# A change to a kernel

A Trainium2 kernel in raw Bass. Each change is traced through the code before it is run; then its result is given, and at the end why.

## The inputs

From the reference program:

~~~python
kernel_name = 'mk_xattn_ffn_d1_seqx_r8_0a059a'
~~~

The reference program's inputs, by name, type and shape:

~~~text
x: float32 [4, 256, 256]
ctx_1024: float32 [4, 256, 128]
L0_xattn_in_proj_w: float32 [256, 128]
L0_xattn_conv_w: float32 [256, 4]
L0_xattn_conv_b: float32 [256]
L0_xattn_x_proj_w: float32 [40, 256]
L0_xattn_dt_proj_w: float32 [256, 8]
L0_xattn_dt_proj_b: float32 [256]
L0_xattn_A_log: float32 [256, 16]
L0_xattn_D: float32 [256]
L0_ffn_Wg: float32 [256, 8]
L0_ffn_w1: float32 [8, 256, 1024]
L0_ffn_w2: float32 [8, 1024, 256]
~~~

## The kernel

This version passes the check below. Parts that the changes do not touch are left out, as marked.

~~~python
from contextlib import ExitStack
import numpy as np
import concourse.bass as bass
from concourse import mybir
F32 = mybir.dt.float32
F32R = mybir.dt.float32r
BF16 = mybir.dt.bfloat16
U32 = mybir.dt.uint32
ALU = mybir.AluOpType
ACT = mybir.ActivationFunctionType
AX = mybir.AxisListType
P = 128
B, L, DM = 4, 256, 256
DC = 128
DI, DS, TAPS, DR = 256, 16, 4, 8
EC = DI // P
T = B * L
TILES = T // P
BT = L // P
NE, TOPK, DFF = 8, 2, 1024
CAP = (5 * T * TOPK // NE + 3) // 4
SLOTS = NE * CAP
ET = (CAP + P - 1) // P
# ... lines 24 to 26 left out
ROW = DM + 2
DROPPED = 8192.0
EPS = 1e-5
CB, DSK, CONVW, ALOG = 0, 1, 2, 2 + TAPS
# ... lines 31 to 33 left out
CIOTA = CDST + TILES
# ... lines 35 to 41 left out
PAIRS = DS // 2
STEPS = B * PAIRS
# ... lines 44 to 50 left out
YBANK, CBANK, BBANK, WBANK, DABANK = 0, 1, 2, 3, 4
V0BANK = DABANK + 2
XBANK = [CBANK] + [BBANK] * (B - 1)
TOPAT, PLACEAT, PICKAT, SLOTAT = 2 * BT * NE, 4 * BT * NE, 6 * BT * NE, 10 * BT * NE
FAR = 8192.0
HALVED = (0, 1, 3, 9, 17) + tuple(PAIRS * b + p for b in range(1, B) for p in (0, 5)) + (28, 30, 31)
# ... lines 57 to 63 stand in the diff
    return range(b * BT, (b + 1) * BT)
def tiles_of(b):
    return slice(b * BT, (b + 1) * BT)
def build(nc, x, ctx_t, inproj_t, xproj_t, dt_small, conv_w, chan, wg, w1, w2, consts, slot_numbers, sel,
# ... lines 68 to 70 left out
    with ExitStack() as ctx:
        def alloc(stack, name, shape, dt=F32):
            return stack.enter_context(nc.sbuf_tensor(name, shape, dt))
        def sb(name, shape, dt=F32):
            return alloc(ctx, name, shape, dt)
# ... lines 76 to 78 left out
        x1 = sb("x1", [P, TILES, DM])
        wgs = sb("wgs", [P, KC, NE])
        w1raw = sb("w1raw", [P, KC, DFF])
        w2raw = sb("w2raw", [P, FC, DM])
        w1hi = sb("w1hi", [P, KC, DFF], F32R)
        w1lo = sb("w1lo", [P, KC, DFF], F32R)
        anegs = sb("anegs", [P, EC, DS])
        tri = sb("tri", [P, P], BF16)
        ones = sb("ones", [P, P], BF16)
        onesf = sb("onesf", [P, P])
        fill = sb("fill", [P, ROW])
        nhalf = sb("nhalf", [P, TILES])
        stats = sb("stats", [P, TILES, 6])
        mvz = sb("mvz", [P, TILES, 2])
        mvx = sb("mvx", [P, TILES, 2])
        vz = sb("vz", [P, TILES])
        rz = sb("rz", [P, TILES])
        pmz = sb("pmz", [P, TILES])
        nmz = sb("nmz", [P, TILES])
        vx = sb("vx", [P, TILES])
        rx = sb("rx", [P, TILES])
        nrx = sb("nrx", [P, TILES])
        nmx = sb("nmx", [P, TILES])
        pmx = sb("pmx", [P, BT])
        top = sb("top", [P, TILES, NE])
        etop = sb("etop", [P, TILES, NE])
        rsum = sb("rsum", [P, TILES])
        oh = sb("oh", [P, TILES, TOPK, NE], BF16)
        over = sb("over", [P, BT, NE])
        ntop = sb("ntop", [P, TILES])
        none0 = sb("none0", [P, BT])
        key = sb("key", [P, BT])
        sloti = sb("sloti", [P, TILES, TOPK], U32)
# ... lines 112 to 114 left out
        xrow = sb("xrow", [P, TILES, TOPK, ROW])
# ... lines 116 to 149 left out
        w2hi = sb("w2hi", [P, FC, DM], F32R)
        w2lo = sb("w2lo", [P, FC, DM], F32R)
# ... lines 152 to 156 left out
        eo = sb("eo", [P, ET, DM])
        so_far = sb("so_far", [P, ET, DM])
        ps = ctx.enter_context(nc.psum_tensor("ps", [P, 8, 2 * L], F32))
        y = ps[:, YBANK, :].rearrange("p (t e) -> p t e", e=DI)
        def by_chunk(bank):
            return ps[:, bank, :].rearrange("p (c t) -> p c t", c=EC)
        def places(b):
            bank = DABANK if b == B - 1 else BBANK
            return ps[:, bank, 0:BT * NE].rearrange("p (t e) -> p t e", e=NE)
        def decays(r):
# ... lines 167 to 173 stand in the diff
            "b_psum b_done c_psum da_done half_done scan_done dbu_done first_dbu mult_half mult_done ysum_done "
            "gate_done x1_done ln_var ln_eps ln_rstd ln_neg ln_scale xn_done xt_psum xt_done lg_psum top_bias top_exp "
            "oh_done pos_psum row_done rowhi_done rowlo_done gates_done slots_done scattered0 scattered1 takes_done numbers_in meta_in "
# ... lines 177 to 180 left out
        def _(sp):
            sp.dma_start(ctxs[:, cols(0)], ctx_t[:, cols(0)]).then_inc(s["ctx_in0"], 16)
            sp.dma_start(xps[:], xproj_t).then_inc(s["xps_in"], 16)
            sp.dma_start(xnat[:, tiles_of(0), :], x[:, tiles_of(0), :]).then_inc(s["x_in0"], 16)
# ... lines 185 to 188 left out
            sp.dma_start(xnat[:, BT:TILES, :], x[:, BT:TILES, :]).then_inc(s["x_in"], 16)
            sp.dma_start(numbers[:], slot_numbers).then_inc(s["numbers_in"], 16)
            sp.dma_start(dtb[:], dt_small[0:1, 2 * DI:3 * DI].to_broadcast([P, DI])).then_inc(s["dtb_in"], 16)
# ... lines 192 to 206 left out
            sp.dma_start(xe_dram.rearrange("(t p) r -> p t r", p=P),
                         fill[:, None, :].to_broadcast([P, SLOTS // P, ROW])).then_inc(s["xe_filled"], 16)
# ... lines 209 to 221 left out
            sp.wait_ge(s["scattered0"], 16 * (B - 1) * BT * TOPK)
# ... lines 223 to 229 left out
            for e in range(1, NE):
                if e == 1:
                    sp.wait_ge(s["xet_psum"], KC)
                    sp.wait_ge(s["scattered1"], 16 * BT * TOPK)
                    rows_in(1)
                    sp.dma_start(meta0[:, 0:2, :], xe_dram[0:2 * P, DM:ROW].rearrange("(t p) r -> p t r", p=P)
                                 ).then_inc(s["meta_in"], 16)
                    sp.dma_start(meta0[0:EROWS[2], 2, :], xe_dram[2 * P:CAP, DM:ROW]
# ... lines 238 to 248 left out
            sp.wait_ge(s["res_out"], 16 * NE * ET)
        @block.gpsimd
        def _(pool):
            nc.gpsimd.memset(onesf[:], 1.0).then_inc(s["ones_made"], 1)
            nc.gpsimd.memset(ones[:], 1.0)
            nc.gpsimd.memset(nhalf[:], -0.5)
            nc.gpsimd.memset(fill[:, 0:DM + 1], 0.0)
            nc.gpsimd.memset(fill[:, DM + 1:ROW], DROPPED).then_inc(s["fill_made"], 1)
            def z_rstd(n, tiles):
                pool.wait_ge(s["z_stats"], n)
                nc.gpsimd.tensor_scalar(vz[:, tiles], mvz[:, tiles, 1], EPS, None, ALU.add).then_inc(s["z_var"], 1)
                pool.wait_ge(s["z_var"], n)
                nc.gpsimd.tensor_tensor(rz[:, tiles], vz[:, tiles], nhalf[:, tiles], ALU.pow
                                        ).then_inc(s["z_rstd"], 1)
                pool.wait_ge(s["z_rstd"], n)
                nc.gpsimd.tensor_tensor(pmz[:, tiles], mvz[:, tiles, 0], rz[:, tiles], ALU.mult
                                        ).then_inc(s["z_mean"], 1)
                pool.wait_ge(s["z_mean"], n)
                nc.gpsimd.tensor_scalar(nmz[:, tiles], pmz[:, tiles], -1.0, None, ALU.mult
                                        ).then_inc(s["z_scale"], 1)
            pool.wait_ge(s["inp_in"], 16)
            pool.wait_ge(s["cw_in"], 16)
            nc.gpsimd.tensor_tensor(cwb[:], cwb[:], inps[:, None, :].to_broadcast([P, TAPS, DI]), ALU.mult
                                    ).then_inc(s["cw_done"], 1)
            pool.wait_ge(s["a_exp"], 1)
            nc.gpsimd.tensor_scalar(anegs[:], anegs[:], -1.0, None, ALU.mult).then_inc(s["a_neg"], 1)
            pool.wait_ge(s["small_in"], 32)
            z_rstd(1, tiles_of(0))
            nc.gpsimd.tensor_copy(tri[:], cst[:, CTRI:CTRI + P])
            nc.gpsimd.tensor_copy(xrow[:, :, :, DM + 1], cst[:, CDST:CDST + TILES, None].to_broadcast([P, TILES, TOPK])
                                  ).then_inc(s["const_done"], 1)
# ... lines 280 to 292 left out
            def softplus_d(b):
                pool.wait_ge(s["sp_exp"], b + 1)
                nc.gpsimd.tensor_scalar(spd, spe, 1.0, -1.0, ALU.add, ALU.add).then_inc(s["sp_d"], 1)
# ... lines 296 to 299 left out
            def softplus_delta(b):
                pool.wait_ge(s["sp_ln"], b + 1)
                pool.wait_ge(s["sp_w"], b + 1)
                nc.gpsimd.tensor_tensor(delta[:, :, cols(b)], spl, spt, ALU.add).then_inc(s["delta_done"], EC)
            def delta_u(b):
                pool.wait_ge(s["delta_done"], EC * (b + 1))
                nc.gpsimd.tensor_tensor(du[:, :, cols(b)], delta[:, :, cols(b)], u[:, :, cols(b)], ALU.mult
                                        ).then_inc(s["du_done"], 1)
            def add_x(b):
                pool.wait_ge(s["gate_done"], b + 1)
                nc.gpsimd.tensor_tensor(x1[:, tiles_of(b), :], x1[:, tiles_of(b), :], xnat[:, tiles_of(b), :], ALU.add
                                        ).then_inc(s["x1_done"], 1)
            def row_rstd(b):
                pool.wait_ge(s["ln_var"], b + 1)
                nc.gpsimd.tensor_scalar(vx[:, tiles_of(b)], mvx[:, tiles_of(b), 1], EPS, None, ALU.add
                                        ).then_inc(s["ln_eps"], 1)
# ... lines 316 to 321 stand in the diff
                pool.wait_ge(s["slots_done"], b + 1)
                pool.wait_ge(s["xn_done"], j + 1)
                for k in range(TOPK):
                    nc.gpsimd.indirect_dma_start(
                        xe_dram, bass.IndirectOffsetOnAxis(ap=sloti[:, j, k:k + 1], axis=0),
                        xrow[:, j, k, :], None, bounds_check=SLOTS - 1, oob_is_err=False
                    ).then_inc(s["scattered0"], 16)
            for j in range(1, STEPS):
# ... lines 330 to 334 left out
                if b >= 0 and b + 1 < B:
                    if p == 3:
                        softplus_d(b + 1)
                        if b == 0:
                            z_rstd(2, slice(BT, TILES))
                        softplus_w(b + 1)
                    if p == 4:
                        softplus_delta(b + 1)
                        delta_u(b + 1)
# ... lines 344 to 350 stand in the diff
            for m in range(WP // 2):
                fs = slice(m * FP * P, (m + 1) * FP * P)
# ... lines 353 to 358 stand in the diff
            nc.gpsimd.tensor_tensor(rx[:, tiles_of(B - 1)], vx[:, tiles_of(B - 1)], nhalf[:, tiles_of(B - 1)], ALU.pow
                                    ).then_inc(s["ln_rstd"], 1)
            pool.wait_ge(s["ln_rstd"], B)
            pool.wait_ge(s["mean_neg"], 1)
            nc.gpsimd.tensor_tensor(nmx[:, tiles_of(B - 1)], pmx[:], rx[:, tiles_of(B - 1)], ALU.mult
                                    ).then_inc(s["ln_scale"], 1)
            nc.gpsimd.tensor_scalar(nrx[:, tiles_of(B - 1)], rx[:, tiles_of(B - 1)], -1.0, None, ALU.mult
                                    ).then_inc(s["ln_neg"], 1)
            pool.wait_ge(s["ln_neg"], B)
            pool.wait_ge(s["oh_done"], B)
# ... lines 369 to 378 stand in the diff
                for t in range(BT):
                    j = (B - 1) * BT + t
# ... lines 381 to 384 left out
                    nc.gpsimd.indirect_dma_start(
                        xe_dram, bass.IndirectOffsetOnAxis(ap=sloti[:, j, k:k + 1], axis=0),
                        xrow[:, j, k, :], None, bounds_check=SLOTS - 1, oob_is_err=False
# ... lines 388 to 425 left out
        def _(act):
            act.dma_start(inps[:], inproj_t).then_inc(s["inp_in"], 16)
            act.dma_start(ch[:], chan).then_inc(s["ch_in"], 16)
            act.dma_start(dts[:], dt_small).then_inc(s["dts_in"], 16)
            act.dma_start(cwb[:], conv_w[None, :, :].to_broadcast([P, TAPS, DI])).then_inc(s["cw_in"], 16)
# ... lines 431 to 437 left out
            def u_silu(b, bank):
                act.wait_ge(s["conv_psum"], b)
                for c in range(EC):
                    nc.scalar.activation(u[:, c, cols(b)], by_chunk(bank)[:, c, :], ACT.Silu,
                                         bias=ch[:, c, CB:CB + 1]).then_inc(s["u_done"], 1)
            def hi_rows(b):
                nc.scalar.activation(stack[:, cols(b)], ps[0:XPC, XBANK[b], 0:L], ACT.Copy).then_inc(s["hi_done"], 1)
            def b_rows(b):
# ... lines 446 to 448 left out
                nc.scalar.activation(brow[0:DS, :], ps[0:DS, XBANK[b], 0:L], ACT.Copy).then_inc(s["brow_done"], 1)
            def decay_exps(b, bank):
                act.wait_ge(s["v_psum"], b + 1)
                if b:
                    act.wait_ge(s["delta_done"], EC * b)
                    nc.scalar.activation(spe, by_chunk(bank), ACT.Abs).then_inc(s["sp_abs"], 1)
# ... lines 455 to 459 left out
                nc.scalar.activation(spe, spe, ACT.Exp, scale=-1.0).then_inc(s["sp_exp"], 1)
# ... lines 461 to 463 left out
            def z_turned(b):
                act.wait_ge(s["zt_psum"], b + 1)
                nc.scalar.activation(zst[:, tiles_of(b), :], ps[:, WBANK, :].rearrange("p (j d) -> p j d", j=BT),
                                     ACT.Copy).then_inc(s["zt_done"], 1)
# ... lines 468 to 486 left out
            def x1_turned(b):
# ... lines 488 to 490 left out
                nc.scalar.activation(xnt[:], by_chunk(BBANK), ACT.Copy).then_inc(s["xt_done"], 1)
            def normalise(j):
                act.wait_ge(s["ln_scale"], j // BT + 1)
                nc.scalar.activation(xrow[:, j, :, 0:DM],
                                     x1[:, j:j + 1, :].to_broadcast([P, TOPK, DM]), ACT.Identity,
                                     bias=nmx[:, j:j + 1], scale=rx[:, j:j + 1]).then_inc(s["xn_done"], 1)
            def row_scales(b):
                act.wait_ge(s["ln_rstd"], b + 1)
                nc.scalar.activation(nrx[:, tiles_of(b)], rx[:, tiles_of(b)], ACT.Copy, scale=-1.0
                                     ).then_inc(s["ln_neg"], 1)
                act.wait_ge(s["ln_neg"], b + 1)
                for j in range(b * BT, (b + 1) * BT):
                    ins = nc.scalar.activation(nmx[:, j:j + 1], mvx[:, j, 0:1], ACT.Copy, scale=nrx[:, j:j + 1])
                ins.then_inc(s["ln_scale"], 1)
            def top_exp(b):
                if b < B - 1:
                    act.wait_ge(s["oh_done"], b + 1)
                    for j in range(b * BT, (b + 1) * BT):
                        ins = nc.scalar.activation(ntop[:, j:j + 1], top[:, j, 0:1], ACT.Copy, scale=nrx[:, j:j + 1])
                    ins.then_inc(s["top_bias"], 1)
# ... lines 511 to 525 stand in the diff
                act.wait_ge(s["h_psum"], FC * e)
                nc.scalar.activation(w1hi[:, :, fs], w1raw[:, :, fs], ACT.Copy
                                     ).then_inc(s["w1hi_done"], 1)
            def split_w2(e, m):
# ... lines 530 to 532 left out
                nc.scalar.activation(w2hi[:, fs, :], w2raw[:, fs, :], ACT.Copy).then_inc(s["w2hi_done"], 1)
            act.wait_ge(s["wdt_psum"], 1)
            nc.scalar.activation(wdt[:], ps[:, YBANK, :].rearrange("p (k d) -> p k d", k=EC), ACT.Copy
                                 ).then_inc(s["wdt_done"], 1)
            act.wait_ge(s["ch_in"], 16)
            for c in range(EC):
                act.wait_ge(s["cv_done"], c + 1)
                nc.scalar.activation(u[:, c, cols(0)], conv0[:, c, :], ACT.Silu, bias=ch[:, c, CB:CB + 1]
                                     ).then_inc(s["u_done"], 1)
# ... lines 542 to 545 left out
            nc.scalar.activation(sels[:], brow[0:XPC, 0:BC], ACT.Copy).then_inc(s["sel_done"], 1)
# ... lines 547 to 555 left out
            def skip_rows(b):
                act.wait_ge(s["u_done"], EC * (b + 1))
                if b:
                    act.wait_ge(s["opened"], b)
                for c in range(EC):
                    ins = nc.scalar.activation(skip[:, c, :], u[:, c, cols(b)], ACT.Copy,
                                               scale=ch[:, c, DSK:DSK + 1])
                ins.then_inc(s["skip_done"], 1)
# ... lines 564 to 569 left out
            for g in range(STEPS):
                b, p = divmod(g, PAIRS)
                if g + 2 < STEPS:
# ... lines 573 to 576 left out
                if b == 0 and p == 6:
                    silu_pieces(2, WBANK, range(BT, 2 * BT + 1), 2)
                if b == 1 and p == 6:
                    silu_pieces(3, WBANK, range(2 * BT + 1, TILES), 2)
                if nb < B and p == 5:
                    skip_rows(nb)
                if nb < B:
# ... lines 584 to 586 left out
                    if p == 2:
                        decay_exps(nb, WBANK)
                        logs(nb)
                if b >= 1:
                    if p == (2 if b == B - 1 else 3):
                        x1_turned(b - 1)
                    if p == (3 if b == B - 1 else 5):
                        row_scales(b - 1)
                        for j in range((b - 1) * BT, b * BT):
# ... lines 596 to 603 stand in the diff
                if b == B - 1 and p in (5, 6):
                    for m in range(WP // 2):
                        split_w2(0, m + (WP // 2 if p == 6 else 0))
# ... lines 607 to 610 left out
            for t in range(BT):
                j = (B - 1) * BT + t
                nc.scalar.activation(xrow[:, j, 0, 0:DM], x1[:, j, :], ACT.Identity,
                                     bias=nmx[:, j:j + 1], scale=rx[:, j:j + 1]).then_inc(s["row_done"], 1)
                act.wait_ge(s["row_done"], t + 1)
                nc.scalar.activation(rowhi[:, t, :], xrow[:, j, 0, 0:DM], ACT.Copy
                                     ).then_inc(s["rowhi_done"], 1)
            top_exp(B - 1)
            def second_row(j):
                nc.scalar.activation(xrow[:, j, 1, 0:DM], x1[:, j, :], ACT.Identity,
                                     bias=nmx[:, j:j + 1], scale=rx[:, j:j + 1]).then_inc(s["xn_done"], 1)
            def rows_hi(e):
                act.wait_ge(s["xet_psum"], e + KC)
                nc.scalar.activation(xthi[:, :, bass.ds(e * CAP, CAP)], ps[:, 6:8, 0:CAP], ACT.Copy
# ... lines 625 to 628 left out
            def expert(e, first, last):
# ... lines 630 to 633 left out
                if not last:
# ... lines 635 to 640 left out
                    nc.scalar.activation(eot[:], ps[:, 4:6, 0:CAP], ACT.Copy).then_inc(s["o_done"], 1)
# ... lines 642 to 652 left out
        def _(pe):
            pe.wait_ge(s["ones_made"], 1)
            def keep_clock(n, bank):
                for _ in range(n):
                    nc.tensor.matmul(ps[:, bank, 0:P], onesf[:], onesf[:], start=True, stop=True)
            def x_proj(b, c, bank):
                return nc.tensor.matmul(ps[0:XPC, bank, 0:L], xps[:, c, :], u[:, c, cols(b)],
                                        start=(c == 0), stop=(c == EC - 1))
            def dt_bias(bank):
                for c in range(EC):
                    for t in range(BT):
                        nc.tensor.matmul(by_chunk(bank)[:, c, t * P:(t + 1) * P], dtb[:, c * P:(c + 1) * P], ident,
                                         start=(c == 0 and t == 0), stop=False, is_transpose=True,
                                         skip_group_check=True)
            def dt_part(b, k, bank):
                for c in range(EC):
                    ins = nc.tensor.matmul(by_chunk(bank)[:, c, :], wdt[:, k, c * P:(c + 1) * P],
                                           u[:, k, cols(b)], start=False, stop=(k == EC - 1),
                                           skip_group_check=True)
                return ins
            def first_dt(k):
                for c in range(EC):
# ... lines 675 to 687 stand in the diff
                    j, c = 2 * b + n // 2, n % 2
                    ins = nc.tensor.transpose(
                        ps[:, WBANK, n * P:(n + 1) * P],
                        zs[:, 2 * b + c, (j % 2) * P:(j % 2 + 1) * P], ident)
                ins.then_inc(s["zt_psum"], 1)
            def b_cast(j, bank):
                for i in range(2):
                    n = 2 * j + i
                    for c in range(EC):
                        ins = nc.tensor.matmul(ps[:, bank, i * L:(i + 1) * L], xps[:, c, n:n + 1].to_broadcast([P, P]),
                                               u[:, c, cols(0)], start=(i == 0 and c == 0), stop=(c == EC - 1),
                                               skip_group_check=True)
                ins.then_inc(s["b_psum"], 1)
# ... lines 701 to 708 stand in the diff
                    n = DS + 2 * p + i
                    ins = nc.tensor.matmul(ps[:, c_bank(g), i * L:(i + 1) * L], sels[:, n:n + 1].to_broadcast([XPC, P]),
                                           stack[:, cols(b)], start=(i == 0), stop=True, skip_group_check=True)
                ins.then_inc(s["c_psum"], 1)
            def open_sums(b):
                pe.wait_ge(s["skip_done"], b + 1)
# ... lines 715 to 719 left out
                ins.then_inc(s["opened"], 1)
            def add_state(g):
                for c in range(EC):
                    if g == STEPS - 1 and c == 0:
                        pe.wait_ge(s["mult_half"], 1)
                    else:
                        pe.wait_ge(s["mult_done"], g + 1)
# ... lines 727 to 733 left out
            def add_zeros(n):
                for i in range(n):
                    nc.tensor.matmul(y[:, i % BT, 0:P], fill[:, 0:P], onesf[:], start=False, stop=False,
                                     skip_group_check=True)
# ... lines 738 to 745 left out
            def turn_x1(b):
                pe.wait_ge(s["x1_done"], b + 1)
                turn(x1[:, tiles_of(b), :], True, True).then_inc(s["xt_psum"], 1)
# ... lines 749 to 766 left out
            def counts(b):
# ... lines 768 to 771 left out
                for k in range(TOPK):
                    last = nc.tensor.matmul(before, tri[:], oh[:, tiles_of(b), k, :], start=False, stop=False,
                                            skip_group_check=True)
                    for t in range(1, BT):
                        last = nc.tensor.matmul(before[:, t:BT, :], ones[:], oh[:, b * BT:(b + 1) * BT - t, k, :],
                                                start=False, stop=False, skip_group_check=True)
                last.then_inc(s["pos_psum"], 1)
# ... lines 779 to 781 left out
            for c, bank in ((0, WBANK), (1, CBANK)):
                nc.tensor.matmul(ps[:, bank, 0:L], inps[:, c * P:(c + 1) * P], ctxs[:, cols(0)],
                                 start=True, stop=True).then_inc(s["xe0_psum"], 1)
# ... lines 785 to 789 left out
            ins.then_inc(s["wdt_psum"], 1)
            keep_clock(6, BBANK)
            pe.wait_ge(s["wdt_done"], 1)
            for k in range(EC):
                pe.wait_ge(s["u_done"], k + 1)
                ins = first_dt(k)
            ins.then_inc(s["v_psum"], 1)
            def project(b, bank):
                for c in range(EC):
                    ins = x_proj(b, c, bank)
# ... lines 800 to 803 left out
            b_cast(1, WBANK)
            pe.wait_ge(s["ctx_in"], 16)
            pe.wait_ge(s["cw_done"], 1)
            conv(1, 0, YBANK)
            pe.wait_ge(s["sel_done"], 1)
            pe.wait_ge(s["brow_done"], 1)
            c_cast(0)
            conv(1, 1, YBANK)
# ... lines 812 to 815 left out
                                       stop=(c == KC - 1))
            ins.then_inc(s["wg_psum"], 1)
# ... lines 818 to 832 stand in the diff
                    else:
# ... lines 834 to 843 stand in the diff
                    pe.wait_ge(s["b_done"], CASTS)
                    pe.wait_ge(s["dtb_in"], 16)
                    project(1, XBANK[1])
                    dt_bias(WBANK)
                    dt_part(1, 0, WBANK)
                    dt_part(1, 1, WBANK).then_inc(s["v_psum"], 1)
                if b >= 1 and nb < B:
                    if p == 0:
                        pe.wait_ge(s["zt_done"], b)
                        dt_bias(WBANK)
# ... lines 854 to 862 stand in the diff
                        pe.wait_ge(s["u_done"], EC * (b + 3))
                    elif nb < B:
                        pe.wait_ge(s["sp_t"], nb + 1)
# ... lines 866 to 868 left out
                if b == B - 1 and p == 4:
                    pe.wait_ge(s["slots_done"], B - 1)
                    turn(xnat[:, tiles_of(B - 1), :], True, False)
# ... lines 872 to 887 left out
            pe.wait_ge(s["scan_done"], SLOTS_DA + STEPS)
            keep_clock(4, DABANK + 1)
            pe.wait_ge(s["gate_done"], B)
            turn(zst[:, tiles_of(B - 1), :], False, True).then_inc(s["xt_psum"], 1)
# ... lines 892 to 918 left out
            def expert(e, first, last):
# ... lines 920 to 969 left out
                for t in range(ET if last else 1):
# ... lines 971 to 985 left out
                    ins.then_inc(s["last_psum" if last else "o_psum"], 1)
# ... lines 987 to 1007 left out
        def _(dve):
            linked = [0]
            def link(ins):
                linked[0] += 1
                ins.then_inc(s["dve_step"], 1)
                dve.wait_ge(s["dve_step"], linked[0])
# ... lines 1014 to 1031 left out
            def softplus_t(b, bank):
# ... lines 1033 to 1035 left out
                nc.vector.scalar_tensor_tensor(out=spt, in0=by_chunk(bank), scalar=0.0, in1=spe,
                                               op0=ALU.max, op1=ALU.add).then_inc(s["sp_t"], 1)
            open_slot(0)
            nc.vector.memset(xe[EROWS[2]:P, 2, :], 0.0).then_inc(s["xe_zeroed"], 1)
            dve.wait_ge(s["ch_in"], 16)
            for k, c, steps in ((0, 0, 0), (1, 0, 1), (0, 1, 0), (2, 0, 2), (1, 1, 3), (3, 0, 4), (2, 1, 5), (3, 1, 6)):
                if k == 0:
                    dve.wait_ge(s["xe0_psum"], c + 1)
                bank = (WBANK, CBANK)[c]
# ... lines 1045 to 1047 left out
                else:
                    dve.wait_ge(s["cv_step"], steps)
# ... lines 1050 to 1052 left out
                ins.then_inc(s["cv_done" if k == TAPS - 1 else "cv_step"], 1)
            dve.wait_ge(s["x_in0"], 16)
            z_variance(range(BT), z_stats(range(BT)))
            for c in range(EC):
                dve.wait_ge(s["sp_abs"], c + 1)
                nc.vector.tensor_scalar(spt[:, c, :], ps[:, V0BANK + c, 0:L], ch[:, c, DTB:DTB + 1], 0.0,
                                        ALU.add, ALU.max).then_inc(s["sp_relu"], 1)
            dve.wait_ge(s["sp_exp"], 1)
            nc.vector.tensor_scalar(spd, spe, 1.0, -1.0, ALU.add, ALU.add).then_inc(s["sp_d"], 1)
            dve.wait_ge(s["sp_relu"], EC)
            nc.vector.tensor_tensor(spt, spt, spe, ALU.add).then_inc(s["sp_t"], 1)
# ... lines 1064 to 1078 left out
            nc.vector.tensor_tensor(
                dbu[0][:], du[:, :, None, cols(0)].to_broadcast([P, EC, 2, L]),
                bsb[0][:, None, 0:2, :].to_broadcast([P, EC, 2, L]), ALU.mult).then_inc(s["first_dbu"], 1)
            def scan(g):
                if g:
                    dve.wait_ge(s["dbu_done"], g)
                else:
                    dve.wait_ge(s["first_dbu"], 1)
                if g >= HRING:
                    dve.wait_ge(s["mult_done"], g - HRING + 1)
                if g not in HALVED:
                    dve.wait_ge(s["da_done"], EC * (g + 1))
                    nc.vector.tensor_tensor_scan(h[g % HRING][:].rearrange("p c n t -> p (c n t)"),
                                                 decays(g % SLOTS_DA).rearrange("p c t -> p (c t)"),
                                                 dbu[g % DRING][:].rearrange("p c n t -> p (c n t)"), 0.0,
                                                 ALU.mult, ALU.add).then_inc(s["scan_done"], 1)
                    return
                for c in range(EC):
                    dve.wait_ge(s["da_done"], EC * g + c + 1)
                    nc.vector.tensor_tensor_scan(h[g % HRING][:, c].rearrange("p n t -> p (n t)"),
                                                 decays(g % SLOTS_DA)[:, c, :],
                                                 dbu[g % DRING][:, c].rearrange("p n t -> p (n t)"), 0.0,
                                                 ALU.mult, ALU.add).then_inc(s["scan_done" if c else "half_done"], 1)
            def mult(g):
                dve.wait_ge(s["scan_done"], SLOTS_DA + g + 1)
                dve.wait_ge(s["c_psum"], g + 1)
                if g >= SUMS:
                    dve.wait_ge(s["ysum_done"], g - SUMS + 1)
                if g < STEPS - 1:
                    nc.vector.tensor_tensor(hc[g % SUMS][:].rearrange("p c n t -> p c (n t)"),
                                            h[g % HRING][:].rearrange("p c n t -> p c (n t)"),
                                            ps[:, c_bank(g):c_bank(g) + 1, :].to_broadcast([P, EC, 2 * L]),
                                            ALU.mult).then_inc(s["mult_done"], 1)
                else:
                    for c in range(EC):
                        nc.vector.tensor_tensor(hc[g % SUMS][:, c].rearrange("p n t -> p (n t)"),
                                                h[g % HRING][:, c].rearrange("p n t -> p (n t)"),
                                                ps[:, c_bank(g), :], ALU.mult
                                                ).then_inc(s["mult_done" if c else "mult_half"], 1)
            def gate_y(b):
# ... lines 1119 to 1121 left out
                nc.vector.tensor_tensor(rows, y[:], zst[:, tiles_of(b), :], ALU.mult).then_inc(s["gate_done"], 1)
# ... lines 1123 to 1132 left out
            def choose(b):
                tiles = tiles_of(b)
# ... lines 1135 to 1150 left out
            def find_key(b):
                dve.wait_ge(s["oh_done"], b + 1)
                link(nc.vector.tensor_tensor(none0[:], oh[:, tiles_of(b), 0, 0], oh[:, tiles_of(b), 1, 0], ALU.add))
                link(nc.vector.tensor_scalar(none0[:], none0[:], -FAR, FAR, ALU.mult, ALU.add))
                dve.wait_ge(s["pos_psum"], b + 1)
                at = places(b)
                link(nc.vector.tensor_tensor(key[:], at[:, :, 0], none0[:], ALU.add))
# ... lines 1158 to 1161 left out
                for t in range(BT):
                    dve.wait_ge(s["rowhi_done"], t + 1)
                    nc.vector.tensor_tensor(rowlo[:, t, :], xrow[:, b * BT + t, 0, 0:DM],
                                            rowhi[:, t, :].bitcast(F32), ALU.subtract).then_inc(s["rowlo_done"], 1)
            def place(b):
                tiles = tiles_of(b)
                dve.wait_ge(s["pos_psum"], b + 1)
                at = places(b)
                link(nc.vector.tensor_tensor(over[:], at, cst[:, CEND:CEND + BT * NE].rearrange("p (t e) -> p t e", e=NE),
                                             ALU.is_ge))
                place_of = ps[:, BBANK, PLACEAT:PLACEAT + BT * NE].rearrange("p (t e) -> p t e", e=NE)
                picked = ps[:, BBANK, PICKAT:PICKAT + BT * TOPK * NE].rearrange("p (t k e) -> p t k e", k=TOPK, e=NE)
                slot = ps[:, BBANK, SLOTAT:SLOTAT + BT * TOPK].rearrange("p (t k) -> p t k", k=TOPK)
                link(nc.vector.scalar_tensor_tensor(out=place_of, in0=over[:], scalar=DROPPED, in1=at,
                                                    op0=ALU.mult, op1=ALU.add))
                link(nc.vector.tensor_tensor(picked, oh[:, tiles, :, :],
# ... lines 1178 to 1188 stand in the diff
                nc.vector.tensor_tensor(w1lo[:, :, fs], w1raw[:, :, fs], w1hi[:, :, fs].bitcast(F32),
                                        ALU.subtract).then_inc(s["w1lo_done"], 1)
            scan(0)
# ... lines 1192 to 1200 stand in the diff
                        lo_rows(nb)
                if b == 0:
                    if p == 1:
                        dve.wait_ge(s["wg_psum"], 1)
                        nc.vector.scalar_tensor_tensor(
                            out=wgs[:], in0=ps[:, BBANK:BBANK + 1, 0:NE].to_broadcast([P, KC, NE]), scalar=-1.0 / DM,
                            in1=wgs[:], op0=ALU.mult, op1=ALU.add).then_inc(s["wg_done"], 1)
# ... lines 1208 to 1211 left out
                    if p == 2:
                        z_variance(range(BT, TILES), ins)
# ... lines 1214 to 1218 left out
                if nb < B and p == (2 if b else 3):
                    softplus_t(nb, WBANK)
                if b >= 1:
                    if p == (3 if b == B - 1 else 5):
# ... lines 1223 to 1230 stand in the diff
            nc.vector.tensor_tensor(x1[:, tiles_of(last), :], zst[:, tiles_of(last), :], xnat[:, tiles_of(last), :],
                                    ALU.add).then_inc(s["x1_done"], 1)
            variance(last, row_stats(last))
            dve.wait_ge(s["ln_var"], B)
            nc.vector.tensor_scalar(vx[:, tiles_of(last)], mvx[:, tiles_of(last), 1], EPS, None, ALU.add
                                    ).then_inc(s["ln_eps"], 1)
            nc.vector.tensor_scalar(pmx[:], mvx[:, tiles_of(last), 0], -1.0, None, ALU.mult).then_inc(s["mean_neg"], 1)
# ... lines 1238 to 1244 stand in the diff
                if e or m:
                    dve.wait_ge(s["w2lo_done"], WP * e + m)
                nc.vector.tensor_tensor(w2lo[:, fs, :], w2raw[:, fs, :], w2hi[:, fs, :].bitcast(F32),
                                        ALU.subtract).then_inc(s["w2lo_done"], 1)
            def metas(e, first):
# ... lines 1250 to 1253 left out
                for t0, t1, rows in ((0, 2, P), (2, 3, EROWS[2])):
                    tiles = bass.ds(e * ET + t0, t1 - t0)
                    two = meta0[0:rows, t0:t1, :] if first else xe[0:rows, t0:t1, DM:ROW]
                    nc.vector.tensor_copy(gates[0:rows, tiles, :], two[:, :, 0:1])
                    nc.vector.tensor_copy(dst[0:rows, tiles, :], two[:, :, 1:2]
# ... lines 1259 to 1269 left out
            def gated_rows(e):
                dve.wait_ge(s["r_psum"], e + 1)
                for t in range(ET):
                    dve.wait_ge(s[f"so_far_in{t}"], 16 * (e + 1))
                    rows = slice(0, EROWS[t])
                    nc.vector.scalar_tensor_tensor(
                        out=eo[rows, t, :], in0=ps[rows, 6 + t // 2, (t % 2) * DM:(t % 2 + 1) * DM],
                        scalar=gates[rows, bass.ds(e * ET + t, 1), 0], in1=so_far[rows, t, :],
                        op0=ALU.mult, op1=ALU.add).then_inc(s["r_done"], 1)
            def last_rows():
                for t in range(ET):
# ... lines 1281 to 1283 left out
                    nc.vector.scalar_tensor_tensor(
                        out=eo[rows, t, :], in0=ps[rows, 4 + t, 0:DM], scalar=gates[rows, (NE - 1) * ET + t:(NE - 1) * ET + t + 1, 0],
                        in1=so_far[rows, t, :], op0=ALU.mult, op1=ALU.add).then_inc(s["r_done"], 1)
# ... lines 1287 to 1355 left out
    ins, feed = {}, {}
# ... lines 1357 to 1359 left out
        ins[name] = nc.dram_tensor("in_" + name, a.shape, mybir.dt.from_np(a.dtype), kind="ExternalInput").ap()
# ... lines 1361 to 1364 left out
~~~

## The check

Each version is built for the chip and then run in the instruction-level simulator with its race detector on. The run must end, and the outputs must be finite and agree with the reference within bounds. A version can fail by a data race, a semaphore race, a deadlock, NaN or inf, wrong values, a read of memory that it has not written, or a refusal by the build. The simulator fills memory that was never written with NaN and refuses most reads of bytes that still belong to an earlier tile.

## Change 1, to the kernel above

~~~diff
--- before.py
+++ after.py
@@ -57,7 +57,7 @@
 def halves(g):
     return sum(1 for n in HALVED if n <= g)
 def c_bank(g):
-    return WBANK if g == STEPS - 1 else CBANK
+    return WBANK if g == STEPS - 2 else CBANK
 def cols(b):
     return slice(b * L, (b + 1) * L)
 def tiles_range(b):
@@ -167,7 +167,7 @@
             return ps[:, DABANK + 2 * r:DABANK + 2 * r + 2, :]
         s = {n: ctx.enter_context(nc.semaphore(n)) for n in (
             "ones_made ctx_in0 ctx_in inp_in dts_in xps_in x_in0 x_in small_in sel_in sel_done w1_in w2_in xe_in fill_made mean_neg xe_zeroed xe_filled "
-            "cw_in ch_in cw_done const_done dtb_in skip_done opened weights_sum xe0_psum wdt_psum wdt_done cv_step cv_done conv_psum u_done "
+            "cw_in ch_in cw_done const_done dtb_in skip_done opened  xe0_psum wdt_psum wdt_done cv_step cv_done conv_psum u_done "
             "xp_psum hi_done brow_done brow_out b_lo_in b_hi_in stack_done v_psum "
             "sp_abs sp_relu sp_exp sp_ln sp_d sp_t sp_w delta_done du_done a_exp a_neg "
             "z_stats z_var z_rstd z_mean z_scale zs_done zt_psum zt_done wg_psum wg_done "
@@ -316,6 +316,12 @@
                 pool.wait_ge(s["ln_eps"], b + 1)
                 nc.gpsimd.tensor_tensor(rx[:, tiles_of(b)], vx[:, tiles_of(b)], nhalf[:, tiles_of(b)], ALU.pow
                                         ).then_inc(s["ln_rstd"], 1)
+            def weigh(b):
+                pool.wait_ge(s["top_exp"], b + 1)
+                pool.wait_ge(s["const_done"], 1)
+                for j in tiles_range(b):
+                    ins = nc.gpsimd.tensor_scalar(xrow[:, j, :, DM], etop[:, j, 0:TOPK], rsum[:, j:j + 1], None, ALU.divide)
+                ins.then_inc(s["gates_done"], 1)
             def send(j):
                 b = j // BT
                 pool.wait_ge(s["gates_done"], b + 1)
@@ -344,7 +350,10 @@
                 if b == 2 and p in (1, 5):
                     if p == 1:
                         pool.wait_ge(s["xe_filled"], 16)
+                        weigh(0)
                     send(0 if p == 1 else 1)
+                if b == 3 and p == 2:
+                    weigh(1)
                 if b == 3 and p in (2, 3):
                     send(p)
                 drive(j)
@@ -353,6 +362,7 @@
                 pool.wait_ge(s["w1hi_done"], m + 1)
                 nc.gpsimd.tensor_tensor(w1lo[:, :, fs], w1raw[:, :, fs], w1hi[:, :, fs].bitcast(F32),
                                         ALU.subtract).then_inc(s["w1lo_done"], 1)
+            weigh(B - 2)
             for j in tiles_range(B - 2):
                 send(j)
             pool.wait_ge(s["ln_eps"], B)
@@ -369,10 +379,7 @@
             nc.gpsimd.tensor_tensor(ntop[:, tiles_of(B - 1)], top[:, tiles_of(B - 1), 0], nrx[:, tiles_of(B - 1)], ALU.mult
                                     ).then_inc(s["top_bias"], 1)
             pool.wait_ge(s["xe_in"], 32)
-            pool.wait_ge(s["weights_sum"], B)
-            for j in tiles_range(B - 1):
-                ins = nc.gpsimd.tensor_scalar(xrow[:, j, :, DM], etop[:, j, 0:TOPK], rsum[:, j:j + 1], None, ALU.mult)
-            ins.then_inc(s["gates_done"], 1)
+            weigh(B - 1)
             pool.wait_ge(s["gates_done"], B)
             pool.wait_ge(s["slots_done"], B)
             for k in range(TOPK):
@@ -511,15 +518,8 @@
                 act.wait_ge(s["top_bias"], b + 1)
                 for j in range(b * BT, (b + 1) * BT):
                     ins = nc.scalar.activation(etop[:, j, :], top[:, j, :], ACT.Exp, bias=ntop[:, j:j + 1],
-                                               scale=rx[:, j:j + 1])
+                                               scale=rx[:, j:j + 1], accum_out=rsum[:, j:j + 1])
                 ins.then_inc(s["top_exp"], 1)
-            def weigh(b):
-                act.wait_ge(s["weights_sum"], b + 1)
-                act.wait_ge(s["const_done"], 1)
-                for j in tiles_range(b):
-                    ins = nc.scalar.activation(xrow[:, j, :, DM], etop[:, j, 0:TOPK], ACT.Copy,
-                                               scale=rsum[:, j:j + 1])
-                ins.then_inc(s["gates_done"], 1)
             def split_w1(e, m):
                 fs = slice(m * FP * P, (m + 1) * FP * P)
                 act.wait_ge(s["w1_in"], 16 * (e + 1))
@@ -596,8 +596,6 @@
                             normalise(j)
                     if p == (4 if b == B - 1 else 6):
                         top_exp(b - 1)
-                    if p == (5 if b == B - 1 else 7):
-                        weigh(b - 1)
                 if b == B - 1 and p in (1, 4):
                     for m in range(WP // 2):
                         split_w1(0, m + (WP // 2 if p == 4 else 0))
@@ -675,13 +673,13 @@
                     ins = nc.tensor.matmul(ps[:, V0BANK + c, 0:L], wdt[:, k, c * P:(c + 1) * P], u[:, k, cols(0)],
                                            start=(k == 0), stop=(k == EC - 1))
                 return ins
-            def conv(b, c, bank):
+            def conv(b, c, bank, taps=range(TAPS)):
                 acc = by_chunk(bank)[:, c, :]
-                for k in range(TAPS):
+                for k in taps:
                     ins = nc.tensor.matmul(acc[:, k:L], cwb[:, TAPS - 1 - k, c * P:(c + 1) * P],
                                            ctxs[:, b * L:(b + 1) * L - k], start=(c == 0 and k == 0),
                                            stop=(k == TAPS - 1), skip_group_check=True)
-                if c == EC - 1:
+                if c == EC - 1 and taps[-1] == TAPS - 1:
                     ins.then_inc(s["conv_psum"], 1)
             def z_turn(b):
                 for n in range(2 * BT):
@@ -701,8 +699,10 @@
             def c_cast(g):
                 b, p = divmod(g, PAIRS)
                 pe.wait_ge(s["stack_done"], b + 1)
-                if g == STEPS - 1:
+                if g == STEPS - 2:
                     pe.wait_ge(s["zt_done"], B)
+                elif g == STEPS - 1:
+                    pe.wait_ge(s["mult_done"], g - 1)
                 elif g:
                     pe.wait_ge(s["mult_done"], g)
                 for i in range(2):
@@ -818,15 +818,15 @@
             for g in range(STEPS):
                 b, p = divmod(g, PAIRS)
                 nb = b + 1
+                if g + 1 < STEPS - 1:
+                    c_cast(g + 1)
+                if g == STEPS - 3:
+                    c_cast(STEPS - 1)
                 if b >= 1:
                     if p == (3 if b == B - 1 else 4):
                         logits(b - 1)
                     if p == (4 if b == B - 1 else 6):
                         counts(b - 1)
-                if g + 1 < STEPS - 1:
-                    c_cast(g + 1)
-                if g == STEPS - 3:
-                    c_cast(STEPS - 1)
                 if p == 0:
                     if b == 0:
                         pe.wait_ge(s["u_done"], 2 * EC)
@@ -834,10 +834,10 @@
                         pe.wait_ge(s["gate_done"], b)
                     open_sums(b)
                 add_state(g).then_inc(s["ysum_done"], 1)
-                if b == B - 1 and p in (2, 3, 4, 5):
+                if b == B - 1 and p in (2, 3, 4, 5, 6):
                     if p == 2:
                         pe.wait_ge(s["fill_made"], 1)
-                    add_zeros((4, 4, 6, 2)[p - 2])
+                    add_zeros((4, 4, 6, 2, 6)[p - 2])
                 if b == 0 and p == 1:
                     pe.wait_ge(s["u_done"], EC * 2)
                     pe.wait_ge(s["wg_done"], 1)
@@ -854,9 +854,14 @@
                         dt_part(nb, 0, WBANK)
                     if p == 1:
                         dt_part(nb, 1, WBANK).then_inc(s["v_psum"], 1)
-                if b + 2 < B and p in (3, 4):
+                if b + 2 < B and p == 3:
                     pe.wait_ge(s["sp_t"], nb + 1)
-                    conv(b + 2, p - 3, WBANK)
+                    conv(b + 2, 0, WBANK, range(0, 3))
+                if b + 2 < B and p == 4:
+                    conv(b + 2, 0, WBANK, range(3, TAPS))
+                    conv(b + 2, 1, WBANK, range(0, 2))
+                if b + 2 < B and p == 5:
+                    conv(b + 2, 1, WBANK, range(2, TAPS))
                 if p == (6, 6, 5, 1)[b]:
                     pe.wait_ge(s["zs_done"], (1, 2, 3, 3)[b])
                     if b + 2 < B:
@@ -1178,11 +1183,6 @@
                                              place_of[:, :, None, :].to_broadcast([P, BT, TOPK, NE]), ALU.mult))
                 link(nc.vector.tensor_reduce(slot, picked, AX.X, ALU.add))
                 nc.vector.tensor_copy(sloti[:, tiles, :], slot).then_inc(s["slots_done"], 1)
-            def sum_weights(b):
-                tiles = tiles_of(b)
-                dve.wait_ge(s["top_exp"], b + 1)
-                link(nc.vector.tensor_reduce(rsum[:, tiles], etop[:, tiles, :], AX.X, ALU.add))
-                nc.vector.reciprocal(rsum[:, tiles], rsum[:, tiles]).then_inc(s["weights_sum"], 1)
             def low_w1(e, m):
                 fs = slice(m * FP * P, (m + 1) * FP * P)
                 dve.wait_ge(s["w1hi_done"], WP * e + m + 1)
@@ -1192,9 +1192,13 @@
             lo_rows(0)
             for g in range(STEPS):
                 b, p = divmod(g, PAIRS)
-                if g + 1 < STEPS:
+                if g < STEPS - 2:
                     scan(g + 1)
-                mult(g)
+                    mult(g)
+                else:
+                    mult(g)
+                    if g + 1 < STEPS:
+                        scan(g + 1)
                 nb = b + 1
                 if nb < B:
                     if p == (1 if b else 2):
@@ -1223,8 +1227,6 @@
                         choose(b - 1)
                     if p == (4 if b == B - 1 else 6):
                         place(b - 1)
-                    if p == (5 if b == B - 1 else 7):
-                        sum_weights(b - 1)
             last = B - 1
             gate_y(last)
             dve.wait_ge(s["gate_done"], B)
@@ -1238,7 +1240,6 @@
             choose(last)
             find_key(last)
             place(last)
-            sum_weights(last)
             def low_w2(e, m):
                 fs = slice(m * FP, (m + 1) * FP)
                 dve.wait_ge(s["w2hi_done"], WP * e + m + 1)
~~~

### Trace

1. Hunks, in order.
- `c_bank`: step 30 rather than 31 of STEPS=32 uses WBANK (bank 3); 31 returns to CBANK (bank 1).
- Semaphore list: `weights_sum` goes.
- Pool gains `weigh(b)`: writes `xrow[:, j, :, DM]` from `etop`, `rsum` with `ALU.divide`; increments `gates_done`.
- Pool calls it at (b2,p1), (b3,p2), after the w1lo loop, and in the tail.
- ACT `top_exp` gains `accum_out=rsum[:, j:j + 1]`; ACT `weigh` and its call go.
- PE `conv` takes `taps`, and `conv_psum` is tied to the last tap.
- `c_cast`: new waits for 30 and 31.
- PE loop: casts move ahead of `logits` and `counts`.
- `add_zeros` adds six matmuls at p=6.
- `conv(b+2)` spreads over p=3, 4, 5.
- DVE: `sum_weights` and its calls go; for g=30, `mult` precedes `scan(31)`.

2. Cast banks. At g=29 the PE runs `c_cast(30)`, waiting `pe.wait_ge(s["zt_done"], B)`, then `c_cast(31)`, waiting `mult_done` >= g-1 = 30. Does 30 free CBANK? `mult_done` rises once per mult, so 30 means mult(0) to mult(29); mult(29) is the last reader of CBANK before 31, since mult(30) reads WBANK. At g=28 `c_cast(29)` waits 29, as before. `c_psum` rises in the order 30, 31, so mult(30), waiting 31, sees its own cast and mult(31), waiting 32, sees the other. WBANK's earlier content is z_turn(3), issued at b=3, p=1; ACT's copy gives the fourth `zt_done`. No cast overwrites an unread one.

3. Could `c_cast(31)` block the PE? It stands before `add_state(29)`, when 29 `ysum_done` increments are issued. It needs mult(29), which waits `ysum_done` >= 30-SUMS; with SUMS at least 1 that is at most 29, already available. mult(29) follows scan(30) on the DVE, and scan(30) waits `da_done`, `dbu_done` and an old `mult_done`. ACT works two steps ahead (`if g + 2 < STEPS`). No printed edge returns to the PE's later work, so the cycle suspected here does not form.

4. DVE tail. g=29: `g < STEPS - 2`, so scan(30), mult(29). g=30: mult(30), scan(31). g=31: mult(31) only. All 32 scans and mults occur once. mult(30) waits `scan_done` SLOTS_DA+31, met by scan(30), which is already issued. scan(31) waits `mult_done` 32-HRING, and dbu. mult(31) waits SLOTS_DA+32, which orders its read after the write as the Trainium skill's VectorE page requires for a read-after-write on one engine. `add_state(30)` waits 31 and `add_state(31)` waits `mult_half`, then 32; both are reached.

5. Casts ahead of `logits`. Iteration g=27: PE issues `c_cast(28)`, waiting 28, that is mult(27). DVE in g=27 does scan(28), mult(27) and only then `choose(2)`, which needs the logits. So mult(27) is not behind the logits. At g=28 `c_cast(29)` needs mult(28), and `place(2)`, which needs `counts(2)`, comes after it. For b=1, p=4: the PE waits mult(12), while choose(0) is at p=5. For p=6, mult(14) precedes place(0). The casts ahead of `logits` and `counts` touch CBANK only; in the loop the printed logits and place regions are in BBANK.

6. Split conv, b=0: p=3 gives c=0, k=0,1,2 with start on k=0; p=4 gives c=0, k=3 and c=1, k=0,1; p=5 gives c=1, k=2,3. Eight matmuls in the former order. Does the zero region suffer? The Trainium skill's PSUM page says the first matmul's flag clears the bank's bits; chunk 1's k=0 covers its full width without the flag, so it overwrites, and later taps add. No printed matmul enters WBANK between p=3 and p=5: casts there are CBANK, and z_turn is at p=6. The `sp_t` wait at p=3 precedes all three parts on the in-order PE. `conv_psum` comes once, as `taps[-1]` is 1 at p=4's c=1 call and 3 at p=5; the default range gives 3 for conv(1,1).

7. Who waits on that later increment? ACT's `silu_pieces(2, WBANK, ...)` at p=6; its body is left out. PE at p=5 needs `c_cast(6)`, hence mult(5), hence scan(6), whose decays ACT issued about g=4. Then z_turn at p=6 waits `u_done` EC*3, behind conv. The order remains acyclic.

8. `add_zeros(6)` at g=30 writes `y[:, i % BT, 0:P]` with `start=False` and operand `fill[:, 0:P]`, zero by the memset over 0:DM+1 and guarded since p=2 by `fill_made`. y is finite and its group open, so adding 0 is neutral; add_state(31) follows on the same queue.

9. Gate weights. The old path reduced all eight `etop[:, tiles, :]`, took the reciprocal and multiplied. Now each activation covers `etop[:, j, :]`, eight values, and the ScalarE tables page says the accumulator output sums the fp32 results along the free dim. The quotient equals the product to rounding. Is `rsum` read before written? Writer: ACT top_exp; reader: Pool after `pool.wait_ge(s["top_exp"], b + 1)`. The increment sits on the second of two ACT instructions in a strict FIFO, so b's two columns are covered. Whether the accumulator starts at zero is the builder's matter and the Trainium skill does not say; it is not a printed fault.

10. Operands of `weigh`: in and out [P, TOPK] fp32, scalar [P,1], all SBUF, so GpSimd's ban on PSUM is respected. `ALU.divide` on Pool: the Trainium skill does not list it either way; Pool already runs `ALU.pow` elementwise. Orientation is in0 over scalar, the intended quotient.

11. Order of `gates_done`: weigh(0) then send(0), send(1); weigh(1) then send(2), send(3); weigh(2) then 4, 5; weigh(3), then the wait for B=4. Each send waits b+1, reached by the Pool itself. Writes to column DM meet no other writer now that ACT's copy is gone; `const_done` writes DM+1.

12. Pool blocking. weigh(0) at b=2 needs ACT's top_exp(0), issued at b=1, p=6; the old send waited for ACT's p=7 block at the same point. weigh(1) needs b=2, p=6; weigh(2) needs b=3, p=4. All are earlier than what was awaited before. The last: Pool issues `top_bias`, ACT answers with top_exp(3), Pool goes on. No printed line still waits on `weights_sum`.

13. Banks after the loop: CBANK is now busy until mult(31). The printed PE tail uses DABANK+1 after all scans, then waits `gate_done` B, which follows the DVE's mults. Lines 872 to 887 are left out and could hold another bank use; nothing printed does.

14. Weighing. No fault is found on the printed lines. The riskiest access is the Pool's read of `rsum`, now produced by ACT's accumulator, closed by `pool.wait_ge(s["top_exp"], b + 1)`; next is the rewriting of CBANK for step 31, closed by `pe.wait_ge(s["mult_done"], g - 1)`. The residual risk is the divide on Pool and the hidden bank uses. The forecast is a pass.

Verdict before the run: it passes the check (chance of passing: 77 in 100).

### Result

The version was refused by the build.

~~~text
AssertionError: tensor_scalar on nc.gpsimd: op0=divide and op1=bypass must each be one of bypass, add, subtract, mult, max, min, is_equal, is_gt, is_ge, is_le, is_lt, the Pool engine's TENSOR_SCALAR op set (neuron-cc: NCC_IXCG966 "Instruction engine check failed (Pool)"; a bit-vector op pair is a Vector-engine-only form there, NCC_IBIR766). not_equal and the bit-vector ops run on nc.vector.tensor_scalar; divide, pow, mod and abs_max on neither engine's tensor_scalar
  line 1363, in kernel: build(nc, out=out, **ins)
  line 250, in build: @block.gpsimd
  line 353, in _: weigh(0)
  line 323, in weigh: ins = nc.gpsimd.tensor_scalar(xrow[:, j, :, DM], etop[:, j, 0:TOPK], rsum[:, j:j + 1], None, ALU.divide)
~~~

## Trying a fix

The build refuses `op0=divide` in `nc.gpsimd.tensor_scalar`: the Pool set listed for that instruction has no divide. The traceback runs from `weigh(0)` (line 353) to the `ALU.divide` line in `weigh` (line 323), which the change added; the old tail used `ALU.mult` on a reciprocal from the DVE's removed `sum_weights`. Nothing has run yet. Step 10 took the op as open because Pool runs `ALU.pow`, but the printed pow is in `tensor_tensor`. All four `weigh` calls share the one line, and no other printed divide exists. The repair must supply 1/`rsum` on Pool. `tensor_tensor` pow with `nhalf` gives `rsum` to the power -0.5, its square is the reciprocal, and `ALU.mult` then applies it. Each read-after-write needs a wait, so `weights_sum` returns, counting two per `b`. The accumulator and DVE removals stay.

~~~diff
--- before.py
+++ after.py
@@ -168,5 +168,5 @@
         s = {n: ctx.enter_context(nc.semaphore(n)) for n in (
             "ones_made ctx_in0 ctx_in inp_in dts_in xps_in x_in0 x_in small_in sel_in sel_done w1_in w2_in xe_in fill_made mean_neg xe_zeroed xe_filled "
-            "cw_in ch_in cw_done const_done dtb_in skip_done opened  xe0_psum wdt_psum wdt_done cv_step cv_done conv_psum u_done "
+            "cw_in ch_in cw_done const_done dtb_in skip_done opened weights_sum xe0_psum wdt_psum wdt_done cv_step cv_done conv_psum u_done "
             "xp_psum hi_done brow_done brow_out b_lo_in b_hi_in stack_done v_psum "
             "sp_abs sp_relu sp_exp sp_ln sp_d sp_t sp_w delta_done du_done a_exp a_neg "
@@ -318,8 +318,15 @@
                                         ).then_inc(s["ln_rstd"], 1)
             def weigh(b):
+                tiles = tiles_of(b)
                 pool.wait_ge(s["top_exp"], b + 1)
+                nc.gpsimd.tensor_tensor(rsum[:, tiles], rsum[:, tiles], nhalf[:, tiles], ALU.pow
+                                        ).then_inc(s["weights_sum"], 1)
+                pool.wait_ge(s["weights_sum"], 2 * b + 1)
+                nc.gpsimd.tensor_tensor(rsum[:, tiles], rsum[:, tiles], rsum[:, tiles], ALU.mult
+                                        ).then_inc(s["weights_sum"], 1)
+                pool.wait_ge(s["weights_sum"], 2 * b + 2)
                 pool.wait_ge(s["const_done"], 1)
                 for j in tiles_range(b):
-                    ins = nc.gpsimd.tensor_scalar(xrow[:, j, :, DM], etop[:, j, 0:TOPK], rsum[:, j:j + 1], None, ALU.divide)
+                    ins = nc.gpsimd.tensor_scalar(xrow[:, j, :, DM], etop[:, j, 0:TOPK], rsum[:, j:j + 1], None, ALU.mult)
                 ins.then_inc(s["gates_done"], 1)
             def send(j):
~~~

Pow in `tensor_tensor` and mult with a `rsum` pointer both stood in the passing kernel, so the refused form is gone. The waits reach 1 to 8 in order, and each `b` rewrites only its own two columns after `top_exp`. Squaring adds only rounding to the gates; the routing is untouched. The remaining risk is a fault that the refusal hid: the accumulator output, the swapped banks, or left-out lines 872 to 887. A pass is more likely than not. Chance of passing: 80 in 100.

The patched version passed the check.

The run confirms that the refusal is gone and that the pow, square and multiply agree with the reference within bounds; nothing was run on a chip. The patch cures the fault. It gives up removing `weights_sum` and adds two Pool instructions per batch. "The repair must supply 1/`rsum` on Pool" was too strong: the version before the change made the reciprocal on the DVE, and restoring it there would also have left Pool only a multiply. "Each read-after-write needs a wait" was not tested: the waits follow `z_rstd`, and the Trainium skill's GPSIMD page describes stale reads across different cores' partitions.

## Why change 1 failed

The rule is per instruction: an op that Pool accepts in one instruction form may be outside another form's set, and the build checks this while the block is traced. Before the change the lines were protected because the DVE's `nc.vector.reciprocal` supplied the inverse, so ACT and, for the last batch, Pool had only to multiply. The message faults only the form of the instruction; the divide was never run, so it says nothing of its values.

On a chip. The build refuses this version, so no program exists and nothing reaches a chip.

The trace in hindsight. Step 10 went wrong. It left `ALU.divide` open and then leaned on "Pool already runs `ALU.pow` elementwise". In the version before the change, the printed uses of `ALU.pow` are all `nc.gpsimd.tensor_tensor`, while the printed Pool `tensor_scalar` lines use add or mult; legality of one instruction's op was carried over to another. By the message, pow itself is outside the `tensor_scalar` set.

The printed code gave a warning, though not the full rule: the passing version paid for a separate `reciprocal` on the DVE and only then multiplied, and no `ALU.divide` stands in its printed lines. Step 14 named the divide on Pool as a residual risk but ranked the `rsum` read above it, and its "No fault is found on the printed lines" was false, since the refused line is printed.

Step 9's remark that the quotient equals the product to rounding is sound, but it speaks of values, not of whether the build takes the instruction. The patched version keeps the accumulator output, the bank swap, the split `conv` and the new DVE order, and it passed, so the check found no second fault behind the refusal.

To carry over. When a change moves arithmetic to another engine or introduces a new ALU op, check that exact triple of engine, instruction and op; the same engine accepting an unusual op in `tensor_tensor` says nothing about `tensor_scalar`.
